# Row mirroring moved to PSUM bank 5, with column sums copied to SBUF by the scalar engine and the column transposes alternating between two banks

A Trainium2 kernel in raw Bass, reviewed for correctness before it was run.

## The reference

~~~python
import numpy as np
import jax
import jax.numpy as jnp
def _softmax(x, axis=-1):
    return jax.nn.softmax(x, axis=axis)
def _gelu(x):
    return jax.nn.gelu(x, approximate=True)
def _silu(x):
    return jax.nn.silu(x)
def _sigmoid(x):
    return jax.nn.sigmoid(x)
def _layernorm(x, axis=-1, eps=1e-05):
    m = jnp.mean(x, axis=axis, keepdims=True)
    v = jnp.var(x, axis=axis, keepdims=True)
    return (x - m) / jnp.sqrt(v + eps)
def _scatter_add(tgt, idx, src, axis=0):
    return tgt.at[idx].add(src)
def _segment_sum(src, seg, n):
    return jax.ops.segment_sum(src, seg, n)
kernel_name = 'mk_adj_resnorm_d1_adj_r2_fb550d'
def setup_inputs(seed: int=0):
    np.random.seed(seed)
    _w = jnp.asarray
    def _rec_inputs():
        import jax
        import jax.numpy as jnp
        _gk = jax.random.key(seed)
        x = 7.22e-05 + 1 * jax.random.normal(jax.random.fold_in(_gk, 1), (2048, 512), jnp.float32)
        _w = (1.0 + jnp.arange(2048, dtype=jnp.float32)) ** (-0.5)
        _w = _w / _w.mean()
        _pij = jnp.clip(0.000976562 * _w[:, None] * _w[None, :], 0.0, 1.0)
        _a = jax.random.uniform(jax.random.fold_in(_gk, 2), (2048, 2048)) < _pij
        _a = jnp.logical_or(_a, jnp.swapaxes(_a, -1, -2))
        _a = jnp.logical_or(_a, jnp.eye(2048, dtype=bool))
        _af = _a.astype(jnp.float32)
        _d = jnp.maximum(_af.sum(-1), 1.0) ** (-0.5)
        _af = _af * _d[..., :, None] * _d[..., None, :]
        adj = _af
        return (x, adj)
    x, adj = _rec_inputs()
    def _L0_gnn_setup():
        import jax, jax.numpy as jnp
        import numpy as np
        N = 4096
        D = 512
        def adjacent_mat(adj):
            adj = adj + jnp.eye(adj.shape[0], dtype=adj.dtype)
            deg = jnp.sum(adj, axis=1)
            dinv = jnp.where(deg > 0, deg ** (-0.5), 0.0).astype(adj.dtype)
            return dinv[:, None] * adj * dinv[None, :]
        key = jax.random.key(seed)
        k1, k2 = jax.random.split(key)
        x = jax.random.normal(k1, (N, D), dtype=jnp.float32)
        Coefficient2 = 1e-08 * jnp.ones((N, N), dtype=jnp.float32)
        A = jax.random.uniform(k2, (N, N), dtype=jnp.float32)
        return {'x': x, 'Coefficient2': Coefficient2, 'A': A}
    _L0_gnn_all = _L0_gnn_setup()
    _L0_gnn_in = {k: v for k, v in _L0_gnn_all.items() if k in ()}
    del _L0_gnn_all
    return {'x': x, 'adj': adj}
def reference(x, adj):
    import jax
    import jax.numpy as jnp
    def _L0_gnn_ref(x, Coefficient2, A):
        import jax, jax.numpy as jnp
        import numpy as np
        N = 4096
        D = 512
        def adjacent_mat(adj):
            adj = adj + jnp.eye(adj.shape[0], dtype=adj.dtype)
            deg = jnp.sum(adj, axis=1)
            dinv = jnp.where(deg > 0, deg ** (-0.5), 0.0).astype(adj.dtype)
            return dinv[:, None] * adj * dinv[None, :]
        A_c = jax.lax.stop_gradient(A)
        adj = adjacent_mat((A_c + A_c.T) * 0.5)
        y = Coefficient2 @ adj
        y = y @ x
        return y
    x = _layernorm(x + _L0_gnn_ref(x, adj, adj), axis=-1)
    return x
_drawn_inputs = setup_inputs
def setup_inputs(seed=0):
    import zlib
    import numpy as np
    out = dict(_drawn_inputs(seed))
    spreads = {}
    factors = {}
    for name, (base, spread) in spreads.items():
        noise = np.random.default_rng([zlib.crc32(name.encode()), seed]).standard_normal(out[name].shape)
        drawn = base * np.exp(spread * noise) if base else spread * noise
        out[name] = jnp.asarray(drawn.astype(out[name].dtype))
    for name, factor in factors.items():
        out[name] = (out[name] * factor).astype(out[name].dtype)
    return out
~~~

## The kernel before

This version passed the check below.

~~~python
def build(nc, x, adj, out):
    from contextlib import ExitStack
    import concourse.bass as bass
    from concourse import mybir
    F32, F32R = mybir.dt.float32, mybir.dt.float32r
    ALU = mybir.AluOpType
    ACT = mybir.ActivationFunctionType
    AXIS = mybir.AxisListType
    P = 128
    N, D = x.shape
    NB = N // P
    G = 4
    NR = NB - G
    CB = 4
    NC = NB // CB
    S = 32
    NS = P // S
    SLOTS = 6
    KEPT = 4
    HALVED = 5
    F = 4
    PANEL = NB * P * F
    LOT = G * P * F
    EPS = 1e-5
    TINY = 1e-30
    REST = [3, 2, 1] + list(range(NR - 1, G - 1, -1))
    MADE = list(range(NR, NB)) + [0] + REST
    GROUPS = [3, 0, 2, 1]
    a_rows = adj.rearrange("(b p) (n c) -> b p n c", p=P, c=P)
    a_cols = adj.rearrange("(k p) (m c) -> m p k c", p=P, c=P)
    a_strips = adj.rearrange("(m q u) (g s c) -> m s q u g c", u=NS, q=S, s=NS, c=P)
    x_rows = x.rearrange("(b p) d -> b p d", p=P)
    out_rows = out.rearrange("(b p) d -> b p d", p=P)
    ctx = ExitStack()
    with ctx:
        place = [1152]
        def at(name, shape, dt, offset):
            return nc.alloc_sbuf_tensor_at(name, shape, dt, offset=offset)
        def room(size):
            offset = place[0]
            place[0] += -(-size // 32) * 32
            return offset
        def sb(name, shape, dt):
            size = F
            for n in shape[1:]:
                size *= n
            return at(name, shape, dt, room(size))
        def sem(name):
            return ctx.enter_context(nc.semaphore(name))
        u_hi = sb("u_hi", [P, NB, D], F32R)
        u_lo_at = room(NB * D * F)
        u_lo = at("u_lo", [P, NB, D], F32R, u_lo_at)
        u_x = at("u_x", [P, NB, D], F32, u_lo_at)
        store_at = room((NR - 1) * PANEL)
        store = at("store", [P, NB, NR - 1, P], F32, store_at)
        store_lo = at("store_lo", [P, NB, NR - 1, P], F32R, store_at)
        w_hi_at = room(2 * PANEL)
        w_hi = at("w_hi", [P, 2, NB, P], F32R, w_hi_at)
        early_at = place[0]
        col_slots = [sb(f"col_slot{j}", [P, NB - 2 - j, P], F32) for j in range(3)]
        c0_at = room(PANEL)
        c0 = at("c0", [P, NB, P], F32, c0_at)
        c0_lo = at("c0_lo", [P, NB, P], F32R, c0_at)
        col_acc = sb("col_acc", [P, NB - 1, P], F32)
        lots_at = room(KEPT * 2 * LOT)
        lots_s, lots_r = [[at(f"lots_{name}{j}", [P, n, 2, G, P], dt, where) for j, (n, where) in
                           enumerate(((KEPT, lots_at), (SLOTS - KEPT, w_hi_at + PANEL)))]
                          for name, dt in (("s", F32), ("r", F32R))]
        w_next = at("w_next", [P, NB, P], F32R, early_at)
        x_res = at("x_res", [P, 2, D], F32, early_at)
        y_out = at("y_out", [P, 2, D], F32, early_at + 2 * D * F)
        z3_at = early_at + PANEL
        z0_at = z3_at + 2 * CB * D * F
        z_raw_at = z0_at + 2 * CB * D * F
        z_raw = at("z_raw", [P, 2, 2, D], F32R, z_raw_at)
        assert z_raw_at + 2 * 2 * D * F <= place[0]
        def panel(p, of=store):
            return of[:, :, p - 1]
        z_early = {g: at(f"z{g}", [P, 2, CB, D], F32R, where) for g, where in ((3, z3_at), (0, z0_at))}
        z_panels = {2: 2, 1: 10}
        strips = [panel(p).rearrange("p (u g) c -> p u g c", u=NS) for p in (1, 9)]
        turned = [panel(p) for p in (8, 7)]
        w2_lo = [panel(p, store_lo) for p in (6, 5)]
        def z_tile(g, h, t):
            if g in z_early:
                return z_early[g][:, h, t]
            k, p = 4 * t + 2 * h, z_panels[g]
            return store_lo[:, k:k + 2, p - 1:p + 1].rearrange("p k m c -> p k (m c)")
        def z_strip(g, part, t):
            if g in z_early:
                return z_early[g][part:part + S, :, t]
            p = z_panels[g]
            return store_lo[part:part + S, 4 * t:4 * t + 4, p - 1:p + 1].rearrange("p k m c -> p k (m c)")
        ident = sb("ident", [P, P], F32)
        ident2 = sb("ident2", [P, P], F32)
        ones = sb("ones", [P, 1], F32)
        mhalf = sb("mhalf", [P, 1], F32)
        part_sum = sb("part_sum", [P, NB, 5], F32)
        row_sum = sb("row_sum", [P, NB], F32)
        deg = sb("deg", [P, NB], F32)
        deg_pos = sb("deg_pos", [P, NB], F32)
        deg_safe = sb("deg_safe", [P, NB], F32)
        deg_pow = sb("deg_pow", [P, NB], F32)
        dinv = sb("dinv", [P, NB], F32)
        dinv_half = sb("dinv_half", [P, NB], F32)
        stats = sb("stats", [P, 2, 6], F32)
        mean_var = sb("mean_var", [P, 2, 2], F32)
        var_eps = sb("var_eps", [P, 2], F32)
        rstd = sb("rstd", [P, 2], F32)
        ps = ctx.enter_context(nc.psum_tensor("ps", [P, 8, CB * P], F32))
        acc_last = [ps[:, m] for m in range(G)]
        acc_first = ps[:, G]
        idle = ps[:, G + 1, 0:P]
        csum = ps[:, G + 1]
        tp = [ps[:, n].rearrange("p (b c) -> p b c", c=P) for n in (G + 2, G + 3)]
        parked = [ps[:, m].rearrange("p (b c) -> p b c", c=P) for m in range(G)]
        acc_rest = [ps[:, G + 3], csum, ps[:, G + 2], ps[:, 0]]
        acc2 = [ps[:, 1], ps[:, 2]]
        s_const = sem("constants_made")
        s_ident = sem("ident_made")
        s_in = [sem(f"step_loaded{k}") for k in range(NB)]
        s_half = [sem(f"step_half_loaded{k}") for k in range(1, HALVED)]
        s_in0 = [sem(f"step0_half_loaded{h}") for h in range(2)]
        s_x = [sem(f"x_loaded{k}") for k in range(NB)]
        s_tc = sem("cols_transposed")
        s_add = sem("row_chunk_added")
        s_c0 = sem("col0_chunk_added")
        s_d0 = sem("col0_diag_added")
        s_diag = sem("store_diag_added")
        s_diagl = sem("lot_diag_added")
        s_tm = sem("row_mirrored_in_psum")
        s_mir = sem("mirror_stored")
        s_mhi = sem("corner_hi_ready")
        s_mlo = sem("corner_lo_ready")
        s_near = sem("next_col_acc_made")
        s_ca = sem("last_col_acc_made")
        s_cb = sem("col_acc_made")
        s_ones = sem("col_sum_in_psum")
        s_rsum = sem("row_summed")
        s_deg = sem("deg_made")
        s_safe = sem("deg_safe_made")
        s_pos = sem("deg_pos_made")
        s_pow = sem("deg_pow_made")
        s_dinv = sem("dinv_made")
        s_dhalf = sem("dinv_half_made")
        s_uh = sem("u_hi_ready")
        s_ul = sem("u_lo_ready")
        s_whi = sem("lot_hi_ready")
        s_wlo = sem("lot_lo_ready")
        s_p0hi = sem("panel0_hi_ready")
        s_p0lo = sem("panel0_lo_ready")
        s_prod = sem("step_multiplied")
        s_hi = sem("rest_hi_ready")
        s_lo = sem("rest_lo_ready")
        s_mm = sem("rest_panel_done")
        s_zh = sem("z_hi_ready")
        s_zl = sem("z_lo_ready")
        s_zstrip = [sem(f"z_in_strips{j}") for j in range(2)]
        s_row2 = [sem(f"strips_loaded{j}") for j in range(2)]
        s_at = sem("strips_turned")
        s_hi2 = sem("hi2_ready")
        s_lo2 = sem("lo2_ready")
        s_mm2 = sem("panel2_done")
        s_xres = [sem(f"xres_loaded{j}") for j in range(2)]
        s_res = sem("residual_added")
        s_stat = sem("stats_made")
        s_var = sem("var_made")
        s_veps = sem("var_eps_made")
        s_rstd = sem("rstd_made")
        s_y = sem("y_normalised")
        s_out = [sem(f"out_stored{j}") for j in range(2)]
        block = ctx.enter_context(nc.Block())
        def slot_of(k):
            return KEPT + k if k < SLOTS - KEPT else k % KEPT
        def lot(k, lots, part):
            j = slot_of(k)
            return lots[0][:, j, part] if j < KEPT else lots[1][:, j - KEPT, part]
        def lot_sum(k):
            return lot(k, lots_s, 0)
        def lot_lo(k):
            return lot(k, lots_r, 0)
        def lot_hi(k):
            return lot(k, lots_r, 1)
        def row(k, b0, b1):
            if b1 == 1:
                return c0[:, 0:1]
            if b0 >= NR:
                return lot_sum(k)[:, b0 - NR:b1 - NR]
            return store[:, k, b0 - 1:b1 - 1]
        def col(k, b0, b1):
            return c0[:, b0:b1] if k == 0 else col_slots[(k - 1) % 3][:, b0 - k - 1:b1 - k - 1]
        def chunks_of(k):
            if k == 0:
                return [(0, 1), (1, 5), (5, 9), (9, NR), (NR, NB)]
            return [(b, min(b + CB, NR)) for b in range(k, NR, CB)] + [(max(k, NR), NB)]
        def chunk_at(k):
            return sum(len(chunks_of(j)) for j in range(k))
        def mirrors_of(k):
            parts = [(i, max(b0, k + 1), b1) for i, (b0, b1) in enumerate(chunks_of(k)) if b1 > k + 1]
            return parts[-1:] + parts[:-1]
        def mirror_at(k):
            return sum(len(mirrors_of(j)) for j in range(1, min(k, NR)))
        MIRRORS = mirror_at(NR)
        FIRST = chunks_of(0)[1:]
        FIRST = [(0, FIRST[0][1])] + FIRST[1:]
        def first_group(k):
            return next(n for n, (b0, b1) in enumerate(FIRST) if b0 <= k < b1)
        def near_chunk(k):
            return chunk_at(k) + next(i for i, (b0, b1) in enumerate(chunks_of(k)) if b0 <= k + 1 < b1) + 1
        def last_part(k):
            return (max(k + 2, NR), NB) if k + 2 < NB else None
        def main_part(k):
            return (k + 2, NR) if k + 2 < NR else None
        def last_parts(k):
            return sum(last_part(j) is not None for j in range(k))
        def main_parts(k):
            return sum(main_part(j) is not None for j in range(k))
        def done_by(k):
            if k < 2 or k >= NR:
                return (G + 1) * max(k, 0)
            return (G + 1) * k - (1 if k == 2 else 2 if k == 3 else 3 if k < 8 else G + 1)
        def bank_of(k, i):
            return i % 2 if k < 2 else 0
        def hi_of(n):
            return w_next if n == 1 else w_hi[:, (n + 1) % 2 if n == 0 else n % 2]
        def w_hi2(j):
            return w_hi[:, 1 - j]
        def place_of(m):
            return S * (m % CB), m // CB
        def z_before(n):
            return 64 * (n // 2)
        @block.sync
        def _(sp):
            def load_first():
                h = 9
                sp.dma_start(c0[:, 1:h], a_cols[0, :, 1:h]).then_inc(s_in0[0], 16)
                sp.dma_start(c0[:, 0:1], a_rows[0, :, 0:1]).then_inc(s_in0[0], 16)
                sp.dma_start(store[:, 0, 0:h - 1], a_rows[0, :, 1:h]).then_inc(s_in0[0], 16)
                sp.dma_start(c0[:, h:NB], a_cols[0, :, h:NB]).then_inc(s_in0[1], 16)
                sp.dma_start(store[:, 0, h - 1:NR - 1], a_rows[0, :, h:NR]).then_inc(s_in0[1], 16)
                sp.dma_start(lot_sum(0), a_rows[0, :, NR:NB]).then_inc(s_in0[1], 16)
                sp.dma_start(u_x[:, 0], x_rows[0]).then_inc(s_x[0], 16)
            def load_step(k):
                early = s_half[k - 1] if k < HALVED else s_in[k]
                if k < NR:
                    sp.dma_start(store[:, k, k - 1:NR - 1], a_rows[k, :, k:NR]).then_inc(early, 16)
                if k < NB - 1:
                    if k > 3:
                        sp.wait_ge(s_tc, chunk_at(k - 2))
                    b = k + 2 * CB if k < HALVED else NB
                    sp.dma_start(col(k, k + 1, b), a_cols[k, :, k + 1:b]).then_inc(early, 16)
                    if b < NB:
                        sp.dma_start(col(k, b, NB), a_cols[k, :, b:NB]).then_inc(s_in[k], 16)
                if k >= SLOTS:
                    sp.wait_ge(s_prod, k - KEPT + 1)
                b = max(k, NR)
                sp.dma_start(lot_sum(k)[:, b - NR:G], a_rows[k, :, b:NB]).then_inc(s_in[k], 16)
                sp.dma_start(u_x[:, k], x_rows[k]).then_inc(s_x[k], 16)
            def z_to_strips(n):
                part, g = place_of(MADE[n])
                sp.wait_ge(s_zl, n + 1)
                for t in (0, 2, 1, 3):
                    sp.dma_start(z_strip(g, part, t).bitcast(F32),
                                 z_raw[S * t:S * t + S, n % 2].bitcast(F32)).then_inc(s_zstrip[n % 2], 16)
            def load_strips(q, j):
                for s in (0, 2, 1, 3):
                    sp.dma_start(strips[j][S * s:S * s + S], a_strips[q, s]).then_inc(s_row2[j], 16)
            load_first()
            for k in range(1, NB):
                load_step(k)
            for n in range(NB):
                z_to_strips(n)
                if n == 7:
                    sp.wait_ge(s_mm, 3)
                    load_strips(0, 0)
                if n == 10:
                    sp.wait_ge(s_mm, 6)
                    load_strips(1, 1)
                if n == 12:
                    for j in range(2):
                        sp.dma_start(x_res[:, j], x_rows[j]).then_inc(s_xres[j], 16)
            def next_panel(q, j):
                sp.wait_ge(s_at, NC * (q + 1))
                load_strips(q + 2, j)
                sp.wait_ge(s_res, q + 1)
                sp.dma_start(x_res[:, j], x_rows[q + 2]).then_inc(s_xres[j], 16)
                store_out(q, j)
            def store_out(q, j):
                sp.wait_ge(s_y, q + 1)
                sp.dma_start(out_rows[q], y_out[:, j]).then_inc(s_out[j], 16)
            with sp.Fori(0, NB // 2 - 1) as i:
                for j in range(2):
                    next_panel(2 * i + j, j)
            for j in range(2):
                store_out(NB - 2 + j, j)
            for j in range(2):
                sp.wait_ge(s_out[j], 16 * (NB // 2))
        @block.gpsimd
        def _(pool):
            nc.gpsimd.memset(ones[:], 1.0).then_inc(s_const, 1)
            nc.gpsimd.memset(ident[:], 0.0).then_inc(s_const, 1)
            nc.gpsimd.memset(ident2[:], 0.0).then_inc(s_const, 1)
            nc.gpsimd.memset(mhalf[:], -0.5).then_inc(s_const, 1)
            nc.gpsimd.memset(col_acc[:], 0.0).then_inc(s_const, 1)
            pool.wait_ge(s_const, 5)
            for t, v in ((ident, 1.0), (ident2, 2.0)):
                nc.gpsimd.affine_select(out=t[:], in_=t[:], compare_op=ALU.not_equal, fill=v, base=0,
                                        pattern=[[-1, P]], channel_multiplier=1).then_inc(s_ident, 1)
            pool.wait_ge(s_ident, 2)
            def accumulate(k, b0, b1, signal):
                nc.gpsimd.tensor_tensor(col_acc[:, b0 - 1:b1 - 1], col_acc[:, b0 - 1:b1 - 1], row(k, b0, b1),
                                        ALU.add).then_inc(signal, 1)
            def invert_root(k):
                pool.wait_ge(s_safe, k + 1)
                nc.gpsimd.tensor_tensor(deg_pow[:, k:k + 1], deg_safe[:, k:k + 1], mhalf[:],
                                        ALU.pow).then_inc(s_pow, 1)
                pool.wait_ge(s_pow, k + 1)
                pool.wait_ge(s_pos, k + 1)
                nc.gpsimd.tensor_tensor(dinv[:, k:k + 1], deg_pow[:, k:k + 1], deg_pos[:, k:k + 1],
                                        ALU.mult).then_inc(s_dinv, 1)
            for k in range(NB):
                if k == 0:
                    pool.wait_ge(s_add, near_chunk(0))
                    accumulate(0, 1, 2, s_near)
                invert_root(k)
                if main_part(k):
                    pool.wait_ge(s_ul, k + 1)
                    pool.wait_ge(s_wlo, k + 1)
                    accumulate(k, *main_part(k), s_cb)
                if k + 1 < NB - 1:
                    pool.wait_ge(s_add, near_chunk(k + 1))
                    pool.wait_ge(s_ca, last_parts(k + 1))
                    pool.wait_ge(s_cb, main_parts(k + 1))
                    accumulate(k + 1, k + 2, k + 3, s_near)
                if 1 <= k < NR:
                    diag = store[:, k, k - 1]
                    nc.gpsimd.tensor_tensor(diag, diag, ident2[:], ALU.add).then_inc(s_diag, 1)
            def rstd_of(q, j):
                pool.wait_ge(s_veps, q + 1)
                nc.gpsimd.tensor_tensor(rstd[:, j:j + 1], var_eps[:, j:j + 1], mhalf[:], ALU.pow).then_inc(s_rstd, 1)
            with pool.Fori(0, NB // 2) as i:
                for j in range(2):
                    rstd_of(2 * i + j, j)
        @block.tensor
        def _(pe):
            def passes(out_, hi, lo, mov_hi, mov_lo, first, last):
                nc.tensor.matmul(out_, hi, mov_hi, start=first, stop=False)
                nc.tensor.matmul(out_, hi, mov_lo, start=False, stop=False)
                return nc.tensor.matmul(out_, lo, mov_hi, start=False, stop=last)
            def first_step():
                for i, (b0, b1) in enumerate(chunks_of(0)):
                    if i in (0, 3):
                        pe.wait_ge(s_in0[i // 3], 48)
                    if i >= 2:
                        pe.wait_ge(s_add, i - 1)
                    for b in range(b0, b1):
                        if i:
                            nc.tensor.transpose(parked[i - 1][:, b - b0], row(0, b, b + 1)[:, 0], ident[:])
                    for b in range(b0, b1):
                        last = nc.tensor.transpose(tp[i % 2][:, b - b0], c0[:, b], ident[:])
                    last.then_inc(s_tc, 1)
            def transpose_cols(k, i, b0, b1):
                pe.wait_ge(s_add, chunk_at(k) + i - (k == 1 and i > 0))
                if k > NR + 1:
                    pe.wait_ge(s_mlo, k - 1 - NR)
                for b in range(b0, b1):
                    src = row(k, b, b + 1) if b == k else col(k, b, b + 1)
                    last = nc.tensor.transpose(tp[bank_of(k, i)][:, b - b0], src[:, 0], ident[:])
                last.then_inc(s_tc, 1)
            def mirror(k, n, i, b0, b1):
                pe.wait_ge(s_add, chunk_at(k) + i + 1)
                if n:
                    pe.wait_ge(s_mir, n)
                for b in range(b0, b1):
                    last = nc.tensor.transpose(tp[1][:, b - b0], row(k, b, b + 1)[:, 0], ident[:])
                last.then_inc(s_tm, 1)
            def mirror_corner(k):
                pe.wait_ge(s_diagl, k - NR + 1)
                pe.wait_ge(s_add, chunk_at(k + 2))
                for b in range(k + 1, NB):
                    last = nc.tensor.transpose(tp[0][:, b - k - 1], row(k, b, b + 1)[:, 0], ident[:])
                last.then_inc(s_tm, 1)
            def col_sums(k):
                pe.wait_ge(s_near, k)
                pe.wait_ge(s_deg, k)
                nc.tensor.matmul(csum[:, k:k + 1], col_acc[:, k - 1], ones[:], start=True, stop=True).then_inc(s_ones, 1)
            def multiply_unit(k, m):
                if m == 0:
                    pe.wait_ge(s_ul, k + 1)
                    pe.wait_ge(s_wlo, k + 1)
                    if k > NR:
                        pe.wait_ge(s_mlo, k - NR)
                if m < G:
                    if k == 0:
                        pe.wait_ge(s_c0, m + 1)
                    last = passes(acc_last[m], lot_hi(k)[:, m], lot_lo(k)[:, m], u_hi[:, k], u_lo[:, k],
                                  k == 0, k == NB - 1)
                else:
                    pe.wait_ge(s_p0lo, first_group(k) + 1)
                    last = passes(acc_first, w_hi[:, 0, k], c0_lo[:, k], u_hi[:, k], u_lo[:, k],
                                  k == 0, k == NB - 1)
                    last.then_inc(s_prod, 1)
            def multiply_rest(n, tiles):
                p = REST[n]
                for t in tiles:
                    if n == 0 and t == 0:
                        pe.wait_ge(s_mir, MIRRORS)
                    if t % CB == 0:
                        pe.wait_ge(s_lo, NC * n + t // CB + 1)
                    last = passes(acc_rest[n % 4], hi_of(n)[:, t], store_lo[:, t, p - 1], u_hi[:, t], u_lo[:, t],
                                  t == 0, t == NB - 1)
                if t == NB - 1:
                    last.then_inc(s_mm, 1)
            def keep_busy(n):
                for _ in range(n):
                    nc.tensor.transpose(idle, ident[:], ident[:])
            pe.wait_ge(s_ident, 2)
            keep_busy(20)
            first_step()
            keep_busy(36)
            units = [(j, m) for j in range(NB) for m in range(G + 1)]
            for k in range(1, NB):
                cols_left = list(enumerate(chunks_of(k)))
                mirrors_left = [(mirror_at(k - 1) + n, m) for n, m in enumerate(mirrors_of(k - 1))] if 2 <= k <= NR else []
                units_left = units[done_by(k - 1):done_by(k)]
                if k < HALVED:
                    pe.wait_ge(s_half[k - 1], 32)
                else:
                    pe.wait_ge(s_in[k], 16 * ((k < NR) + (k < NB - 1) + 1))
                if k > NR:
                    t = CB * (k - NR - 1)
                    cols_left = []
                    transpose_cols(k, 0, *chunks_of(k)[0])
                    col_sums(k)
                    multiply_rest(0, [t])
                    mirror_corner(k - 1)
                    multiply_rest(0, range(t + 1, t + CB))
                first = k <= NR
                while cols_left or mirrors_left or units_left:
                    if cols_left:
                        i, (b0, b1) = cols_left.pop(0)
                        if k < HALVED and i == 2:
                            pe.wait_ge(s_in[k], 32)
                        transpose_cols(k, i, b0, b1)
                    if mirrors_left:
                        n, (i, b0, b1) = mirrors_left.pop(0)
                        mirror(k - 1, n, i, b0, b1)
                    if units_left and (units_left[0][0] < k - 1 or k == 1 or not cols_left and not mirrors_left):
                        multiply_unit(*units_left.pop(0))
                    if first:
                        col_sums(k)
                        first = False
            multiply_rest(0, range(CB * (NB - NR - 1), NB - 1))
            for unit in units[done_by(NB - 1):]:
                multiply_unit(*unit)
            multiply_rest(0, range(NB - 1, NB))
            for n in range(1, len(REST)):
                if n == 2:
                    pe.wait_ge(s_mlo, G - 1)
                elif n > 2:
                    pe.wait_ge(s_zl, n + 2 if n > 3 else 1)
                multiply_rest(n, range(NB))
            def multiply2(q, j, ready=lambda i: None):
                for i, g in enumerate(GROUPS):
                    ready(i)
                    pe.wait_ge(s_lo2, NC * q + i + 1)
                    for t in range(CB):
                        last = passes(acc2[j], w_hi2(j)[:, CB * g + t], w2_lo[j][:, CB * g + t],
                                      z_tile(g, 0, t), z_tile(g, 1, t),
                                      i == 0 and t == 0, i == NC - 1 and t == CB - 1)
                last.then_inc(s_mm2, 1)
            def z_ready(i):
                for j in range(2):
                    pe.wait_ge(s_zstrip[j], 128 * (i + 1))
            multiply2(0, 0, z_ready)
            multiply2(1, 1)
            with pe.Fori(1, NB // 2) as i:
                for j in range(2):
                    q = 2 * i + j
                    pe.wait_ge(s_res, q - 1)
                    multiply2(q, j)
        @block.scalar
        def _(act):
            def lot_high(k):
                if k < NR:
                    act.wait_ge(s_add, chunk_at(k + 1))
                else:
                    act.wait_ge(s_diagl, k - NR + 1)
                b = max(k, NR) - NR
                nc.scalar.activation(lot_hi(k)[:, b:G], lot_sum(k)[:, b:G], ACT.Copy).then_inc(s_whi, 1)
            def store_mirrors(k, n0, n1):
                for n, (i, b0, b1) in list(enumerate(mirrors_of(k)))[n0:n1]:
                    act.wait_ge(s_tm, mirror_at(k) + n + 1)
                    nc.scalar.activation(store[:, b0:b1, k - 1], tp[1][:, 0:b1 - b0], ACT.Copy).then_inc(s_mir, 1)
            def corner_high(k):
                act.wait_ge(s_tm, MIRRORS + k - NR + 1)
                act.wait_ge(s_prod, NB - KEPT)
                j = slot_of(k + 1)
                nc.scalar.activation(lots_r[0][:, j:j + NB - 1 - k, 1, k - NR], tp[0][:, 0:NB - 1 - k],
                                     ACT.Copy).then_inc(s_mhi, 1)
            def first_high(n):
                act.wait_ge(s_c0, n + 1)
                if n == 0:
                    act.wait_ge(s_d0, 1)
                b0, b1 = FIRST[n]
                nc.scalar.activation(w_hi[:, 0, b0:b1], c0[:, b0:b1], ACT.Copy).then_inc(s_p0hi, 1)
            def u_high(k):
                act.wait_ge(s_x[k], 16)
                act.wait_ge(s_dinv, k + 1)
                nc.scalar.activation(u_hi[:, k], u_x[:, k], ACT.Copy, scale=dinv[:, k:k + 1]).then_inc(s_uh, 1)
            def rest_high(n, cs=range(NC)):
                if n == 0:
                    act.wait_ge(s_prod, SLOTS - KEPT)
                elif n == 1:
                    act.wait_ge(s_tc, chunk_at(NB))
                elif n == 2:
                    act.wait_ge(s_prod, NB)
                else:
                    act.wait_ge(s_mm, n - 1 if n > 3 else 1)
                act.wait_ge(s_mir, mirror_at(REST[0] + 1) if n == 0 else MIRRORS)
                act.wait_ge(s_diag, REST[0] if n == 0 else NR - 1)
                for c in cs:
                    nc.scalar.activation(hi_of(n)[:, CB * c:CB * c + CB], store[:, CB * c:CB * c + CB, REST[n] - 1],
                                         ACT.Copy).then_inc(s_hi, 1)
            def z_high(n, src):
                m = MADE[n]
                if n >= 2:
                    act.wait_ge(s_zstrip[n % 2], z_before(n))
                nc.scalar.activation(z_raw[:, n % 2, 0], src, ACT.Copy, scale=dinv_half[:, m:m + 1]).then_inc(s_zh, 1)
            def z_rest(n):
                act.wait_ge(s_mm, n + 1)
                z_high(G + 1 + n, acc_rest[n % 4])
            for k in range(NB):
                if 1 <= k - 1 < NR:
                    store_mirrors(k - 1, 0, 1)
                if 2 <= k <= NR:
                    u_high(k - 1)
                if 1 <= k - 1 < NR:
                    store_mirrors(k - 1, 1, NC)
                if k > NR:
                    corner_high(k - 1)
                lot_high(k)
                if k == 0 or k >= NR:
                    u_high(k)
                if k < len(FIRST):
                    first_high(k)
                if NR - NC <= k < NR:
                    rest_high(0, range(k - NR + NC, k - NR + NC + 1))
            rest_high(1)
            act.wait_ge(s_prod, NB)
            act.wait_ge(s_dhalf, 1)
            z_high(0, acc_last[0])
            z_high(1, acc_last[1])
            rest_high(2)
            z_high(2, acc_last[2])
            z_high(3, acc_last[3])
            z_high(4, acc_first)
            z_rest(0)
            rest_high(3)
            z_rest(1)
            for n in range(2, len(REST) - 2):
                z_rest(n)
                rest_high(n + 2)
            def high2(q, j):
                act.wait_ge(s_mm2, q - 1)
                high2_chunks(q, j)
            def high2_chunks(q, j):
                for i, g in enumerate(GROUPS):
                    act.wait_ge(s_at, NC * q + i + 1)
                    nc.scalar.activation(w_hi2(j)[:, CB * g:CB * g + CB], turned[j][:, CB * g:CB * g + CB],
                                         ACT.Copy).then_inc(s_hi2, 1)
            z_rest(len(REST) - 2)
            high2_chunks(0, 0)
            z_rest(len(REST) - 1)
            high2_chunks(1, 1)
            with act.Fori(1, NB // 2) as i:
                for j in range(2):
                    high2(2 * i + j, j)
        @block.vector
        def _(dve):
            def add_chunk(k, i, b0, b1):
                dve.wait_ge(s_tc, chunk_at(k) + i + 1)
                w = row(k, b0, b1)
                bank = tp[bank_of(k, i)]
                nc.vector.scalar_tensor_tensor(w, bank[:, 0:b1 - b0], 1.0, w, ALU.mult, ALU.add,
                                               accum_out=part_sum[:, k, i:i + 1]).then_inc(s_add, 1)
            def degrees(k):
                n = len(chunks_of(k))
                dve.wait_ge(s_add, chunk_at(k + 1))
                if n > 1:
                    nc.vector.tensor_reduce(row_sum[:, k:k + 1], part_sum[:, k, 0:n], AXIS.X, ALU.add).then_inc(s_rsum, 1)
                else:
                    nc.vector.tensor_scalar(row_sum[:, k:k + 1], part_sum[:, k, 0:1], 1.0, None, ALU.mult).then_inc(s_rsum, 1)
                dve.wait_ge(s_rsum, k + 1)
                if k == 0:
                    nc.vector.tensor_scalar(deg[:, 0:1], row_sum[:, 0:1], 0.5, None, ALU.mult).then_inc(s_deg, 1)
                else:
                    dve.wait_ge(s_ones, k)
                    nc.vector.tensor_scalar(deg[:, k:k + 1], csum[:, k:k + 1], row_sum[:, k:k + 1], 0.5, ALU.add,
                                            ALU.mult).then_inc(s_deg, 1)
                dve.wait_ge(s_deg, k + 1)
                nc.vector.tensor_scalar(deg_safe[:, k:k + 1], deg[:, k:k + 1], 1.0, TINY, ALU.add,
                                        ALU.max).then_inc(s_safe, 1)
                nc.vector.tensor_scalar(deg_pos[:, k:k + 1], deg[:, k:k + 1], -1.0, None, ALU.is_gt).then_inc(s_pos, 1)
            def sum_lot(k):
                b0, b1 = last_part(k)
                nc.vector.tensor_tensor(col_acc[:, b0 - 1:b1 - 1], col_acc[:, b0 - 1:b1 - 1], row(k, b0, b1),
                                        ALU.add).then_inc(s_ca, 1)
            def add_col0(n):
                b0, b1 = chunks_of(0)[n + 1]
                nc.vector.tensor_tensor(c0[:, b0:b1], parked[n][:, 0:b1 - b0], c0[:, b0:b1], ALU.add).then_inc(s_c0, 1)
            def first_low(n):
                dve.wait_ge(s_p0hi, n + 1)
                b0, b1 = FIRST[n]
                nc.vector.tensor_tensor(c0_lo[:, b0:b1], c0[:, b0:b1], w_hi[:, 0, b0:b1], ALU.subtract).then_inc(s_p0lo, 1)
            def lot_low(k):
                dve.wait_ge(s_whi, k + 1)
                dve.wait_ge(s_ca, last_parts(k + 1))
                if k + 1 >= NR:
                    dve.wait_ge(s_near, min(k + 1, NB - 1))
                if 1 <= k < NR:
                    dve.wait_ge(s_tm, mirror_at(k) + 1)
                elif NR <= k < NB - 1:
                    dve.wait_ge(s_tm, MIRRORS + k - NR + 1)
                b = max(k, NR) - NR
                nc.vector.tensor_tensor(lot_lo(k)[:, b:G], lot_sum(k)[:, b:G], lot_hi(k)[:, b:G],
                                        ALU.subtract).then_inc(s_wlo, 1)
            def corner_low(k):
                dve.wait_ge(s_mhi, k - NR + 1)
                j = slot_of(k + 1)
                slots = slice(j, j + NB - 1 - k)
                nc.vector.tensor_tensor(lots_r[0][:, slots, 0, k - NR], tp[0][:, 0:NB - 1 - k],
                                        lots_r[0][:, slots, 1, k - NR], ALU.subtract).then_inc(s_mlo, 1)
            def u_low(k):
                dve.wait_ge(s_uh, k + 1)
                nc.vector.scalar_tensor_tensor(u_lo[:, k], u_x[:, k], dinv[:, k:k + 1], u_hi[:, k],
                                               ALU.mult, ALU.subtract).then_inc(s_ul, 1)
            def rest_low(n, cs=range(NC)):
                dve.wait_ge(s_cb, main_parts(REST[0] if n == 0 else NB))
                dve.wait_ge(s_near, REST[0] if n == 0 else NB - 1)
                for c in cs:
                    dve.wait_ge(s_hi, NC * n + c + 1)
                    tiles = slice(CB * c, CB * c + CB)
                    nc.vector.tensor_tensor(store_lo[:, tiles, REST[n] - 1], store[:, tiles, REST[n] - 1],
                                            hi_of(n)[:, tiles], ALU.subtract).then_inc(s_lo, 1)
            def z_low(n, src):
                m = MADE[n]
                dve.wait_ge(s_zh, n + 1)
                nc.vector.scalar_tensor_tensor(z_raw[:, n % 2, 1], src, dinv_half[:, m:m + 1], z_raw[:, n % 2, 0],
                                               ALU.mult, ALU.subtract).then_inc(s_zl, 1)
            dve.wait_ge(s_const, 5)
            dve.wait_ge(s_ident, 2)
            for k in range(NB):
                n = len(chunks_of(k))
                for i, (b0, b1) in enumerate(chunks_of(k)):
                    add_chunk(k, i, b0, b1)
                    if k == 1 and i == 0:
                        first_low(0)
                    if 2 <= k < NR and i == 0:
                        lot_low(k - 1)
                    if 2 <= k < NR and i == 1:
                        u_low(k - 1)
                degrees(k)
                if k == 0:
                    nc.vector.tensor_tensor(c0[:, 0], c0[:, 0], ident2[:], ALU.add).then_inc(s_d0, 1)
                if last_part(k):
                    if k >= 1:
                        dve.wait_ge(s_ca, last_parts(k))
                    sum_lot(k)
                if k == 0:
                    lot_low(0)
                    u_low(0)
                    for n in range(len(FIRST)):
                        add_col0(n)
                if k >= NR and last_part(k):
                    dve.wait_ge(s_ca, last_parts(k + 1))
                if NR <= k < NB - 1:
                    dve.wait_ge(s_near, k + 1)
                if k >= NR:
                    diag = lot_sum(k)[:, k - NR]
                    nc.vector.tensor_tensor(diag, diag, ident2[:], ALU.add).then_inc(s_diagl, 1)
                if k > NR:
                    corner_low(k - 1)
                if k >= NR:
                    lot_low(k - 1)
                if k == NR:
                    u_low(k - 1)
                if k >= NR:
                    u_low(k)
                if 2 <= k <= len(FIRST):
                    first_low(k - 1)
                if NR - NC <= k < NR:
                    rest_low(0, range(k - NR + NC, k - NR + NC + 1))
            lot_low(NB - 1)
            nc.vector.tensor_scalar(dinv_half[:], dinv[:], 0.5, None, ALU.mult).then_inc(s_dhalf, 1)
            rest_low(1)
            z_low(0, acc_last[0])
            z_low(1, acc_last[1])
            rest_low(2)
            z_low(2, acc_last[2])
            z_low(3, acc_last[3])
            z_low(4, acc_first)
            def z_rest(n):
                z_low(G + 1 + n, acc_rest[n % 4])
            def turn(q, i, j):
                g = GROUPS[i]
                nc.vector.transpose(turned[j][:, CB * g:CB * g + CB].rearrange("p t (q u) -> p u t q", u=NS),
                                    strips[j][:, :, g].rearrange("p u (t b) -> p u t b", b=S)).then_inc(s_at, 1)
            def low2(q, i, j):
                dve.wait_ge(s_hi2, NC * q + i + 1)
                tiles = slice(CB * GROUPS[i], CB * GROUPS[i] + CB)
                nc.vector.tensor_tensor(w2_lo[j][:, tiles], turned[j][:, tiles], w_hi2(j)[:, tiles],
                                        ALU.subtract).then_inc(s_lo2, 1)
            z_rest(0)
            rest_low(3)
            z_rest(1)
            for n in range(2, len(REST) - 2):
                z_rest(n)
                rest_low(n + 2)
                if n >= len(REST) - 4:
                    q = n - (len(REST) - 4)
                    dve.wait_ge(s_row2[q], 64)
                    dve.wait_ge(s_mm, n + 1)
                    for i in range(NC):
                        turn(q, i, q)
            z_rest(len(REST) - 2)
            for i in range(NC):
                low2(0, i, 0)
            z_rest(len(REST) - 1)
            for i in range(NC):
                low2(1, i, 1)
            def panel2(q, i, j):
                dve.wait_ge(s_row2[j], 64 * i + 64)
                dve.wait_ge(s_lo2, NC * (q - 1))
                turn(q, 0, j)
                dve.wait_ge(s_mm2, q - 1)
                for c in range(1, NC):
                    turn(q, c, j)
                    low2(q, c - 1, j)
                low2(q, NC - 1, j)
            def finish(q, i, j, again):
                dve.wait_ge(s_xres[j], 16 * i + 16)
                if again:
                    dve.wait_ge(s_out[j], 16 * i)
                dve.wait_ge(s_mm2, q + 1)
                nc.vector.tensor_tensor(y_out[:, j], acc2[j], x_res[:, j], ALU.add).then_inc(s_res, 1)
                dve.wait_ge(s_res, q + 1)
                nc.vector.bn_stats(stats[:, j], y_out[:, j]).then_inc(s_stat, 1)
                dve.wait_ge(s_ident, 2)
                dve.wait_ge(s_stat, q + 1)
                nc.vector.bn_aggr(mean_var[:, j], stats[:, j]).then_inc(s_var, 1)
                dve.wait_ge(s_var, q + 1)
                nc.vector.tensor_scalar(var_eps[:, j:j + 1], mean_var[:, j, 1:2], EPS, None,
                                        ALU.add).then_inc(s_veps, 1)
                dve.wait_ge(s_rstd, q + 1)
                nc.vector.tensor_scalar(y_out[:, j], y_out[:, j], mean_var[:, j, 0:1], rstd[:, j:j + 1],
                                        ALU.subtract, ALU.mult).then_inc(s_y, 1)
            finish(0, 0, 0, False)
            panel2(2, 1, 0)
            finish(1, 0, 1, False)
            with dve.Fori(1, NB // 2 - 1) as i:
                for j in range(2):
                    q = 2 * i + j
                    panel2(q + 1, i + j, 1 - j)
                    finish(q, i, j, True)
            panel2(NB - 1, NB // 2 - 1, 1)
            finish(NB - 2, NB // 2 - 1, 0, True)
            finish(NB - 1, NB // 2 - 1, 1, True)
def kernel(x, adj):
    import numpy as np
    import concourse.bacc as bacc
    from concourse import mybir
    from concourse.bass_utils import run_bass_kernel_spmd
    nc = bacc.Bacc("TRN2", target_bir_lowering=False, num_devices=1, dynamic_dma_scratch_size=1024)
    arrays = {"x": np.ascontiguousarray(x), "adj": np.ascontiguousarray(adj)}
    aps = [nc.dram_tensor(n, a.shape, mybir.dt.float32, kind="ExternalInput").ap() for n, a in arrays.items()]
    out = nc.dram_tensor("out", arrays["x"].shape, mybir.dt.float32, kind="ExternalOutput").ap()
    build(nc, *aps, out)
    return run_bass_kernel_spmd(nc, [arrays], core_ids=[0]).results[0]["out"]
~~~

## The change

The change lets the column transposes of steps 1 to 11 ping-pong between PSUM banks 6 and 7, so the tensor engine can run one chunk ahead of the vector engine's adds. Row mirrors leave bank 7 for bank 5 and come in parts of at most three blocks, so the fourth block of bank 5 still holds the column sums. The scalar engine copies each column sum into `csum_s`, and the degree computation reads it there. Waits and issue order on the tensor, scalar and vector engines are adjusted to the new layout.

~~~diff
--- before.py
+++ after.py
@@ -95,8 +95,9 @@
         ident2 = sb("ident2", [P, P], F32)
         ones = sb("ones", [P, 1], F32)
         mhalf = sb("mhalf", [P, 1], F32)
         part_sum = sb("part_sum", [P, NB, 5], F32)
+        csum_s = sb("csum_s", [P, NB], F32)
         row_sum = sb("row_sum", [P, NB], F32)
         deg = sb("deg", [P, NB], F32)
         deg_pos = sb("deg_pos", [P, NB], F32)
         deg_safe = sb("deg_safe", [P, NB], F32)
@@ -110,12 +111,13 @@
         ps = ctx.enter_context(nc.psum_tensor("ps", [P, 8, CB * P], F32))
         acc_last = [ps[:, m] for m in range(G)]
         acc_first = ps[:, G]
         idle = ps[:, G + 1, 0:P]
-        csum = ps[:, G + 1]
+        csum = ps[:, G + 1, (CB - 1) * P:]
         tp = [ps[:, n].rearrange("p (b c) -> p b c", c=P) for n in (G + 2, G + 3)]
+        tm = ps[:, G + 1].rearrange("p (b c) -> p b c", c=P)
         parked = [ps[:, m].rearrange("p (b c) -> p b c", c=P) for m in range(G)]
-        acc_rest = [ps[:, G + 3], csum, ps[:, G + 2], ps[:, 0]]
+        acc_rest = [ps[:, G + 3], ps[:, G + 1], ps[:, G + 2], ps[:, 0]]
         acc2 = [ps[:, 1], ps[:, 2]]
         s_const = sem("constants_made")
         s_ident = sem("ident_made")
         s_in = [sem(f"step_loaded{k}") for k in range(NB)]
@@ -135,8 +137,9 @@
         s_near = sem("next_col_acc_made")
         s_ca = sem("last_col_acc_made")
         s_cb = sem("col_acc_made")
         s_ones = sem("col_sum_in_psum")
+        s_csr = sem("col_sum_stored")
         s_rsum = sem("row_summed")
         s_deg = sem("deg_made")
         s_safe = sem("deg_safe_made")
         s_pos = sem("deg_pos_made")
@@ -195,10 +198,12 @@
             return [(b, min(b + CB, NR)) for b in range(k, NR, CB)] + [(max(k, NR), NB)]
         def chunk_at(k):
             return sum(len(chunks_of(j)) for j in range(k))
         def mirrors_of(k):
-            parts = [(i, max(b0, k + 1), b1) for i, (b0, b1) in enumerate(chunks_of(k)) if b1 > k + 1]
-            return parts[-1:] + parts[:-1]
+            ends = [(max(b - CB + 1, k + 1), b) for b in range(NB, k + 1, 1 - CB)]
+            return [(next(i for i, (c0, c1) in enumerate(chunks_of(k)) if c0 < b1 <= c1), b0, b1) for b0, b1 in ends]
+        def lot_mirrored(k):
+            return mirror_at(k) + sum(b1 > NR for _, _, b1 in mirrors_of(k))
         def mirror_at(k):
             return sum(len(mirrors_of(j)) for j in range(1, min(k, NR)))
         MIRRORS = mirror_at(NR)
         FIRST = chunks_of(0)[1:]
@@ -219,9 +224,9 @@
             if k < 2 or k >= NR:
                 return (G + 1) * max(k, 0)
             return (G + 1) * k - (1 if k == 2 else 2 if k == 3 else 3 if k < 8 else G + 1)
         def bank_of(k, i):
-            return i % 2 if k < 2 else 0
+            return (chunk_at(k) + i) % 2 if k < NR else 0
         def hi_of(n):
             return w_next if n == 1 else w_hi[:, (n + 1) % 2 if n == 0 else n % 2]
         def w_hi2(j):
             return w_hi[:, 1 - j]
@@ -359,21 +364,25 @@
                     for b in range(b0, b1):
                         last = nc.tensor.transpose(tp[i % 2][:, b - b0], c0[:, b], ident[:])
                     last.then_inc(s_tc, 1)
             def transpose_cols(k, i, b0, b1):
-                pe.wait_ge(s_add, chunk_at(k) + i - (k == 1 and i > 0))
+                pe.wait_ge(s_add, chunk_at(k) + i - (k < NR))
                 if k > NR + 1:
                     pe.wait_ge(s_mlo, k - 1 - NR)
                 for b in range(b0, b1):
                     src = row(k, b, b + 1) if b == k else col(k, b, b + 1)
                     last = nc.tensor.transpose(tp[bank_of(k, i)][:, b - b0], src[:, 0], ident[:])
                 last.then_inc(s_tc, 1)
-            def mirror(k, n, i, b0, b1):
+            def mirror(k, n, i, b0, b1, with_sums):
                 pe.wait_ge(s_add, chunk_at(k) + i + 1)
                 if n:
                     pe.wait_ge(s_mir, n)
+                if with_sums:
+                    col_sums(k + 1)
+                else:
+                    pe.wait_ge(s_csr, k - (n == mirror_at(k)))
                 for b in range(b0, b1):
-                    last = nc.tensor.transpose(tp[1][:, b - b0], row(k, b, b + 1)[:, 0], ident[:])
+                    last = nc.tensor.transpose(tm[:, b - b0], row(k, b, b + 1)[:, 0], ident[:])
                 last.then_inc(s_tm, 1)
             def mirror_corner(k):
                 pe.wait_ge(s_diagl, k - NR + 1)
                 pe.wait_ge(s_add, chunk_at(k + 2))
@@ -381,9 +390,9 @@
                     last = nc.tensor.transpose(tp[0][:, b - k - 1], row(k, b, b + 1)[:, 0], ident[:])
                 last.then_inc(s_tm, 1)
             def col_sums(k):
                 pe.wait_ge(s_near, k)
-                pe.wait_ge(s_deg, k)
+                pe.wait_ge(s_csr, k - 1)
                 nc.tensor.matmul(csum[:, k:k + 1], col_acc[:, k - 1], ones[:], start=True, stop=True).then_inc(s_ones, 1)
             def multiply_unit(k, m):
                 if m == 0:
                     pe.wait_ge(s_ul, k + 1)
@@ -434,18 +443,18 @@
                     col_sums(k)
                     multiply_rest(0, [t])
                     mirror_corner(k - 1)
                     multiply_rest(0, range(t + 1, t + CB))
-                first = k <= NR
+                first = k == 1
                 while cols_left or mirrors_left or units_left:
                     if cols_left:
                         i, (b0, b1) = cols_left.pop(0)
                         if k < HALVED and i == 2:
                             pe.wait_ge(s_in[k], 32)
                         transpose_cols(k, i, b0, b1)
                     if mirrors_left:
                         n, (i, b0, b1) = mirrors_left.pop(0)
-                        mirror(k - 1, n, i, b0, b1)
+                        mirror(k - 1, n, i, b0, b1, n == mirror_at(k - 1) + 1)
                     if units_left and (units_left[0][0] < k - 1 or k == 1 or not cols_left and not mirrors_left):
                         multiply_unit(*units_left.pop(0))
                     if first:
                         col_sums(k)
@@ -490,9 +499,12 @@
                 nc.scalar.activation(lot_hi(k)[:, b:G], lot_sum(k)[:, b:G], ACT.Copy).then_inc(s_whi, 1)
             def store_mirrors(k, n0, n1):
                 for n, (i, b0, b1) in list(enumerate(mirrors_of(k)))[n0:n1]:
                     act.wait_ge(s_tm, mirror_at(k) + n + 1)
-                    nc.scalar.activation(store[:, b0:b1, k - 1], tp[1][:, 0:b1 - b0], ACT.Copy).then_inc(s_mir, 1)
+                    nc.scalar.activation(store[:, b0:b1, k - 1], tm[:, 0:b1 - b0], ACT.Copy).then_inc(s_mir, 1)
+            def store_sums(k):
+                act.wait_ge(s_ones, k)
+                nc.scalar.activation(csum_s[:, k:k + 1], csum[:, k:k + 1], ACT.Copy).then_inc(s_csr, 1)
             def corner_high(k):
                 act.wait_ge(s_tm, MIRRORS + k - NR + 1)
                 act.wait_ge(s_prod, NB - KEPT)
                 j = slot_of(k + 1)
@@ -535,9 +547,13 @@
                     store_mirrors(k - 1, 0, 1)
                 if 2 <= k <= NR:
                     u_high(k - 1)
                 if 1 <= k - 1 < NR:
-                    store_mirrors(k - 1, 1, NC)
+                    store_mirrors(k - 1, 1, 2)
+                if k >= 1:
+                    store_sums(k)
+                if 1 <= k - 1 < NR:
+                    store_mirrors(k - 1, 2, NB)
                 if k > NR:
                     corner_high(k - 1)
                 lot_high(k)
                 if k == 0 or k >= NR:
@@ -594,10 +610,10 @@
                 dve.wait_ge(s_rsum, k + 1)
                 if k == 0:
                     nc.vector.tensor_scalar(deg[:, 0:1], row_sum[:, 0:1], 0.5, None, ALU.mult).then_inc(s_deg, 1)
                 else:
-                    dve.wait_ge(s_ones, k)
-                    nc.vector.tensor_scalar(deg[:, k:k + 1], csum[:, k:k + 1], row_sum[:, k:k + 1], 0.5, ALU.add,
+                    dve.wait_ge(s_csr, k)
+                    nc.vector.tensor_scalar(deg[:, k:k + 1], csum_s[:, k:k + 1], row_sum[:, k:k + 1], 0.5, ALU.add,
                                             ALU.mult).then_inc(s_deg, 1)
                 dve.wait_ge(s_deg, k + 1)
                 nc.vector.tensor_scalar(deg_safe[:, k:k + 1], deg[:, k:k + 1], 1.0, TINY, ALU.add,
                                         ALU.max).then_inc(s_safe, 1)
@@ -618,9 +634,9 @@
                 dve.wait_ge(s_ca, last_parts(k + 1))
                 if k + 1 >= NR:
                     dve.wait_ge(s_near, min(k + 1, NB - 1))
                 if 1 <= k < NR:
-                    dve.wait_ge(s_tm, mirror_at(k) + 1)
+                    dve.wait_ge(s_tm, lot_mirrored(k))
                 elif NR <= k < NB - 1:
                     dve.wait_ge(s_tm, MIRRORS + k - NR + 1)
                 b = max(k, NR) - NR
                 nc.vector.tensor_tensor(lot_lo(k)[:, b:G], lot_sum(k)[:, b:G], lot_hi(k)[:, b:G],
@@ -656,11 +672,11 @@
                     add_chunk(k, i, b0, b1)
                     if k == 1 and i == 0:
                         first_low(0)
                     if 2 <= k < NR and i == 0:
+                        u_low(k - 1)
+                    if 2 <= k < NR and i == 1:
                         lot_low(k - 1)
-                    if 2 <= k < NR and i == 1:
-                        u_low(k - 1)
                 degrees(k)
                 if k == 0:
                     nc.vector.tensor_tensor(c0[:, 0], c0[:, 0], ident2[:], ALU.add).then_inc(s_d0, 1)
                 if last_part(k):
~~~

## The check

The check is the build for the chip, then a run in the instruction-level simulator with its race detector on. The run must end, and the outputs must be finite and agree with the reference within bounds. The ways it can end:

A. it passes
B. a data race: two accesses to the same memory (SBUF, PSUM or DRAM) that nothing orders, a PSUM bank conflict among them
C. a semaphore race: a wait that different increments can meet, or an increment or clear that is not ordered with a wait and can change what the wait sees
D. deadlock or hang: instructions wait on each other for ever, whether the build finds the cycle, the simulator stops, or the run times out
E. NaN or inf turns up in an output or on the way
F. wrong values: finite, but they differ from the reference by more than the check allows
G. a read of memory that was never written or still holds another tile's data, or an access out of bounds
H. the build refuses the kernel: no space, an operand or instruction that the hardware rules do not allow, or a check of the builder such as low-precision accumulation
I. the chip stops the program with an error

## The review, before the run

Numbers used: NB=16, NR=12, G=4, CB=4. `mirrors_of` now gives 5,5,4,4,4,3,3,3,2,2,2 parts for rows 1 to 11, so MIRRORS is 37.

**Bank 5, the place of least trust.** In steps 1 to 15 three kinds of access now share it:
- PE mirrors write `tm[:, 0:3]`, columns 0–383.
- PE column sums write `csum[:, k]`, column 384+k.
- ACT reads both, in `store_mirrors` and `store_sums`.

The bytes are disjoint, but the bank and all partitions are the same. The Trainium skill's PSUM page says two engines in one bank and quadrant collide even at different columns, so these accesses must be ordered by bank. The old code did that: `col_sums` waited on `s_deg` although each sum has its own column.

ACT's order in iteration k is mirror 0 of row k-1, `u_high`, mirror 1, `store_sums(k)`, then mirrors 2 onward. PE issues `col_sums(k+1)` inside the second mirror of row k. A third mirror of row k must therefore wait for `store_sums(k+1)`, which is `s_csr` ≥ k+1. The code has `pe.wait_ge(s_csr, k - (n == mirror_at(k)))`, which asks only for k. `col_sums(k+1)` had already waited for k, so this wait adds nothing.

Row 1 worked out:
- At n=1 PE issues `col_sums(2)` and the second mirror. ACT stores that mirror, so `s_mir` is 2, and then starts `store_sums(2)`, reading `ps[:, 5, 386]`.
- At n=2 PE waits for `s_mir` ≥ 2 and `s_csr` ≥ 1. Both can hold before that read ends, and PE then writes `ps[:, 5, 0:384]`.

No other wait helps. The `s_add` waits reach only DVE adds that precede `degrees(2)`, the consumer of that sum. `u_low(1)` and `lot_low(1)` depend on ACT work placed before `store_sums(2)`. Rows 1 to 8 all have a third mirror. ACT starts the sum copy right after the `s_mir` increment that releases PE, so a real overlap is plausible.

The first mirror has the same gap. For row k it needs `s_csr` ≥ k and asks for k-1. Usually `s_mir` ≥ `mirror_at(k)` covers it, because a later ACT mirror follows `store_sums(k)`. Rows 9 and 10 have only two mirrors, so rows 10 and 11 are uncovered. Row 1 has n=0 and skips the `s_mir` wait altogether.

**Opposite direction in bank 5.** `col_sums` inside `mirror` follows the `s_mir` wait. For k ≥ 13, `s_csr` ≥ k-1 implies the last mirror was stored, by ACT order. `multiply_rest(1)` reuses the bank after `s_lo` from DVE work behind `degrees(15)`, which waited for `s_csr` ≥ 15. Safe.

**Banks 6 and 7.** Chunk c uses bank c%2 and PE waits for `s_add` ≥ c-1, so chunk c-2 has been added. From row 12 the bank is 0 with a full wait. `add_chunk` uses the same `bank_of`, and `first_step`'s i%2 agrees. `multiply_rest(0)` enters bank 7 after `s_add` ≥ `chunk_at(13)`. Safe.

**Lots.** Parts ending at 16 and 13 both read lot blocks. `lot_mirrored` counts exactly these two before `lot_low` overwrites the sum in place. Safe.

**Counts and deadlock.** `s_ones` and `s_csr` each get 15 increments: step 1, the second mirror in steps 2–12, and steps 13–15. Every row has a second mirror. PE's second mirror needs `s_near` ≥ k, and the pool supplies that from DVE work of row k-1, so moving `lot_low` to i==1 closes no cycle. Each new semaphore has a single producing engine.

**Data.** Mirrors cover k+1 to 15 once. Part index i names the chunk holding the last block, and adds are in order. `csum_s` column 0 is never read. SBUF ends near 227,500 of 229,376 bytes. Numerics are unchanged, since the fp32 sum is only copied.

Chances: A 16%, B 76%, C 1%, D 3%, E 0.5%, F 1.5%, G 0.5%, H 1%, I 0.5%.

Forecast: B

## The result

The version failed with a data race.

~~~text
PsumBankConflict: PSUM bank conflict (core 0): PE WRITE(ps) and the earlier Activation READ(ps) both use PSUM bank 5, partitions 0-31, and nothing orders them: the earlier instruction is Activation instruction #4 and engine PE is only synchronized with Activation instructions through #3. Two engines may not access one 2048-byte PSUM bank within the same 32-partition quadrant at the same time, reads included and whether or not their bytes overlap (here partitions 0-127 on Activation and 0-127 on PE): the bank is one single-ported RAM per partition and the hardware does not arbitrate. On trn2 the NEFF runs to completion and NRT reports TRAINIUM_NC_ERROR_TYPE_PSUM_COLLISION (NRT_EXEC_COMPLETED_WITH_ERR, code 1004), a colliding read can return corrupted data and a colliding Activation or DVE write is mostly dropped; measured for every pairing of a PE write, an Activation read or write and a DVE read or write in one block, clean across quadrants and across banks. Order the two with a semaphore wait, or put them on different banks. (neuron-cc's scheduler fences such pairs, in a pass concourse does not run; Tile serializes the accesses to each PSUM bank.)
Prior Instruction I-2238 : ACT Activation wait:S[col_sum_in_psum]>=1 out=[dt.float32@csum_s_76_set+1:[[16, 128], [1, 1]]] in=[dt.float32@ps_set+2945:[[4096, 128], [1, 1]], 0, 1, 0] func=ActivationFunctionType.Copy  update:S[col_sum_stored]++1
Current Instruction I-721 :  PE Matmult wait:S[col_sum_stored]>=0 out=[dt.float32@ps_set+2560:[[4096, 128], [1, 128]]] in=[dt.float32@ident_71_set:[[128, 128], [1, 128]], dt.float32@lots_s1_62_set+1152:[[2048, 128], [1, 128]]] start_tensor_calc=True stop_tensor_calc=True is_transpose=True tile_size=(128, 128) tile_position=(0, 0) 
~~~

## The repair

A later version passed the same check. Against the failing version:

~~~diff
--- before.py
+++ after.py
@@ -379,7 +379,7 @@
                 if with_sums:
                     col_sums(k + 1)
                 else:
-                    pe.wait_ge(s_csr, k - (n == mirror_at(k)))
+                    pe.wait_ge(s_csr, k + (n > mirror_at(k)))
                 for b in range(b0, b1):
                     last = nc.tensor.transpose(tm[:, b - b0], row(k, b, b + 1)[:, 0], ident[:])
                 last.then_inc(s_tm, 1)
~~~

## Why

The change puts two users with two engines each into PSUM bank 5. PE writes the mirrors to `tm[:, 0:3]` and the column sums to `csum`. ACT reads both, in `store_mirrors` and in the new `store_sums`. The bytes are disjoint, but bank and partitions are the same, so every PE write there must wait for every earlier ACT read. The wait meant for the sum read asks for one too few:

`pe.wait_ge(s_csr, k - (n == mirror_at(k)))`

**The reported pair.**
- The ACT read is at `ps_set+2945` = 5·512 + 384 + 1 and writes `csum_s` + 1. That is `store_sums(1)`. It is the fourth ACT instruction in code order, after `lot_high(0)`, `u_high(0)` and `first_high(0)`, which agrees with "#4".
- The PE write is at `ps_set+2560`, the start of bank 5. Its source is `lots_s1` + 1152 = 1024 + 128: slot 1 of the second lot array, sum part, block 1. That is row 1, block 13, the first transpose of `mirror(1, 0, 3, 13, 16)` in step 2.
- With k = 1 and n = 0 = `mirror_at(1)`, the wait value is 1 - 1 = 0. The message prints it: `wait:S[col_sum_stored]>=0`. Such a wait orders nothing.

No other wait closes the gap. `if n:` skips the `s_mir` wait for n = 0. Before this write PE has waited for `s_add` ≥ 8 in `transpose_cols(2, 0, ...)` and ≥ 9 in `mirror`. Add 9 is the last of row 1, and DVE issues it before `degrees(1)`, where `s_csr` ≥ 1 is awaited. The unit (0, 4) in step 1 waits for `s_p0lo` ≥ 1, which leads back to `first_high(0)`. That agrees with PE being synchronized "through #3".

**The second gap in the same line.** By the code, the third mirror of row k follows `col_sums(k+1)` and needs `s_csr` ≥ k+1. It asked only for k, which `col_sums(k+1)` had already awaited. Later mirrors of the row are covered, because their `s_mir` wait needs the third mirror's store, which ACT issues after `store_sums(k+1)`. The failing run stopped at the first-mirror pair, so it does not show this one.

**The repair.** `pe.wait_ge(s_csr, k + (n > mirror_at(k)))` asks for k at the first mirror and k+1 from the third on. The second mirror takes the `with_sums` branch and never reaches the line. ACT alone raises `s_csr`, once per `store_sums` and in order, so the value k means that the read of sum k has completed. This orders the accesses and does not merely quiet the checker.

It adds no cycle. `store_sums(1)` needs `col_sums(1)`, issued in PE's step 1. `store_sums(k+1)` needs `col_sums(k+1)`, which PE issues in the second mirror of row k, before the third.

The alternating `bank_of`, `lot_mirrored`, the swapped `u_low` and `lot_low`, and `degrees` reading `csum_s` have no part in the fault. All are unchanged in the version that passed.

**Not settled.** No run had only half of the repair, so whether the checker would also have reported the third mirrors, or the first mirrors of rows 10 and 11, is not run. Nothing shown times the two accesses.

## On a chip

It would do harm whenever the PE write and the ACT read overlap: the Trainium skill's PSUM page says two engines in one bank and quadrant raise a collision error (status 1004) even at disjoint columns, and that colliding reads mostly return wrong data. Here a wrong read would give a wrong column sum and so a wrong degree. Whether the two would overlap in time on a given run is not shown.

## The review in hindsight

The forecast was right, and so were the bank, the two accesses and the line. The deciding step was to ask what value each mirror's `s_csr` wait needs by ACT's program order, and to reject the `s_add` waits because those adds precede `degrees`.

One flaw lies in the order of weight. The review worked out row 1's third mirror and called its overlap plausible, then gave the pair the tool reported a single closing sentence: "Row 1 has n=0 and skips the `s_mir` wait altogether." Putting k = 1 and n = 0 into the line gives a wait for 0, the plainest hole, and PE reaches it earlier than the third mirror. Neither gap needed a timing argument: the tool's message reports that nothing orders its pair, not that the two overlapped.

## What to carry to other kernels

When a buffer moves into a PSUM bank that already has a user, list every access to that bank by engine, and for each access, reads included, find the wait that covers every earlier access by another engine. Disjoint columns do not help, because the collision rule goes by bank and quadrant. Put the first trip's numbers into each wait: a threshold that comes to 0, or to a value the engine has already waited for on that semaphore, adds no order.
